# A change to a kernel

A Trainium2 kernel in Tile for eight cores. Each change is traced through the code before it is run; then its result is given, and at the end why.

## The inputs

From the reference program:

~~~python
kernel_name = 'mk_xattn_ffn_d1_seqx_r8_701e8e'
~~~

The reference program's inputs, by name, type and shape, before any split over the cores:

~~~text
x: bfloat16 [4, 256, 256]
ctx_2048: bfloat16 [4, 256, 256]
mask_BxS2_ff1: bfloat16 [4, 256]
L0_xattn_Wq: bfloat16 [256, 256]
L0_xattn_bq: bfloat16 [256]
L0_xattn_Wk: bfloat16 [256, 256]
L0_xattn_bk: bfloat16 [256]
L0_xattn_Wv: bfloat16 [256, 256]
L0_xattn_bv: bfloat16 [256]
L0_xattn_Wqf: bfloat16 [64, 16]
L0_xattn_Wkf: bfloat16 [64, 16]
L0_xattn_Wo: bfloat16 [256, 256]
L0_xattn_bo: bfloat16 [256]
L0_ffn_gate_w: bfloat16 [256, 8]
L0_ffn_w1: bfloat16 [8, 256, 1024]
L0_ffn_b1: bfloat16 [8, 1024]
L0_ffn_w2: bfloat16 [8, 1024, 256]
L0_ffn_b2: bfloat16 [8, 256]
L0_ffn_wd: bfloat16 [8, 256, 32]
L0_ffn_wu: bfloat16 [8, 32, 256]
L0_ffn_sw1: bfloat16 [256, 1024]
L0_ffn_sb1: bfloat16 [1024]
L0_ffn_sw2: bfloat16 [1024, 256]
L0_ffn_sb2: bfloat16 [256]
L0_ffn_swd: bfloat16 [256, 32]
L0_ffn_swu: bfloat16 [32, 256]
~~~

## The kernel

This version passes the check below. Lines that stand in the diff are not repeated here, as marked.

~~~python
import numpy as np
import ml_dtypes
from concourse import mybir
F32 = mybir.dt.float32
BF = mybir.dt.bfloat16
ALU = mybir.AluOpType
ACT = mybir.ActivationFunctionType
ALL = ("core_a", "core_b", "hbm")
PAIR = ("core_a", "core_b")
GROUPS = [list(range(8))]
CAP = 160
NS = 2 * CAP
NA = 128
NB = NS - NA
def input_shard_spec():
    spec = {
        "x": (PAIR, "hbm", None),
        "ctx_2048": (PAIR, None, None),
        "mask_BxS2_ff1": (PAIR, None),
    }
    for n in ("w1", "w2", "wd", "wu"):
        spec["L0_ffn_" + n] = (ALL, None, None)
    for n in ("b1", "b2"):
        spec["L0_ffn_" + n] = (ALL, None)
    return spec
# ... lines 26 to 33 stand in the diff
    tri = (p[:, None] <= p[None, :]).astype(np.float64)
    iota = np.broadcast_to(np.arange(NS)[None, :] - CAP, (128, NS))
    return np.concatenate([center[0:128], center[128:256], tri, iota], axis=1).astype(ml_dtypes.bfloat16)
def kernel(tc, ins, outs):
    nc = tc.nc
    W = {k.replace("L0_xattn_", "").replace("L0_ffn_", ""): v for k, v in ins.items()}
    ca_d = nc.inline_tensor(_const_a(), name="cst_a")
    cb_d = nc.inline_tensor(_const_b(), name="cst_b")
    with tc.sbuf_pool(name="sb", bufs=1) as sb, tc.psum_pool(name="psp", bufs=8) as pp:
        def T(shape, dt, name):
            return sb.tile(shape, dt, name=name)
        comm = dict(
            every=T([128, 8, 256], BF, "every"),
            oh=T([128, 8, 2], BF, "oh"),
            rsall=T([128, 8, 1], F32, "rsall"),
            sown=T([128, 8, 1], F32, "sown"),
            yA=T([128, 8, 256], BF, "yAall"),
            yB=T([128, 8, 256], BF, "yBall"),
# ... lines 52 to 62 stand in the diff
        cc.remote_dma_broadcast_einops(dst[:], src[:], remote_sem=cc.sems[sem], **kw)
# ... lines 64 to 83 stand in the diff
    wk = T([128, 2, 256], BF, "wk")
# ... lines 85 to 92 stand in the diff
    boc = T([128, 2], BF, "boc")
    msk = T([128, 2], BF, "msk")
    gw = T([128, 2, 8], BF, "gw")
    w1 = T([128, 2, 1024], BF, "w1")
    w2 = T([128, 8, 256], BF, "w2")
    wd = T([128, 2, 32], BF, "wd")
    wu = T([32, 256], BF, "wu")
    b1 = T([1, 1024], BF, "b1")
    b2 = T([1, 256], BF, "b2")
    sw1 = T([128, 2, 1024], BF, "sw1")
    sw2 = T([128, 8, 256], BF, "sw2")
    swd = T([128, 2, 32], BF, "swd")
    swu = T([32, 256], BF, "swu")
    sb1 = T([1, 1024], BF, "sb1")
    sb2 = T([1, 256], BF, "sb2")
    def two(a):
        return a.rearrange("(t p) d -> p t d", p=128)
# ... lines 110 to 450 stand in the diff
~~~

## The check

Each version is built for the chip and then run in the instruction-level simulator with its race detector on. The run must end, and the outputs must be finite and agree with the reference within bounds. A version can fail by a data race, a semaphore race, a deadlock, NaN or inf, wrong values, a read of memory that it has not written, or a refusal by the build. The simulator fills memory that was never written with NaN and refuses most reads of bytes that still belong to an earlier tile. Tile gives a tile its slot at its first write; tiles of one tag take their slots in the order in which the code first writes them, while other ready work may be reordered; a deadlock over slots is found when the kernel is built.

## Change 1, to the kernel above

~~~diff
--- before.py
+++ after.py
@@ -26,8 +26,7 @@
 def _const_a():
     p = np.arange(128)
     ident = np.eye(128)
-    mask8 = (p[:, None] // 16 == np.arange(8)[None, :]).astype(np.float64)
-    return np.concatenate([ident, mask8], axis=1).astype(ml_dtypes.bfloat16)
+    return ident.astype(ml_dtypes.bfloat16)
 def _const_b():
     p = np.arange(128)
     center = np.concatenate([np.eye(256) - 1.0 / 256, np.full((256, 1), 1.0 / 256)], axis=1)
@@ -52,11 +51,16 @@
             yC=T([64, 8, 256], BF, "yCall"),
             ofull=T([128, 8, 256], BF, "ofull"),
         )
-        with tc.collective(replica_groups=GROUPS, shared_outs=[v[:] for v in comm.values()], sems=8) as cc:
+        ET = mybir.EngineType
+        with (
+            tc.collective(replica_groups=GROUPS, shared_outs=[v[:] for v in comm.values()], sems=8) as cc,
+            tc.manual_schedule(engines={ET.PE, ET.Activation, ET.DVE, ET.Pool, ET.SP}),
+        ):
             _body(tc, nc, ins, outs[0], W, ca_d, cb_d, sb, pp, T, comm, cc)
 def _body(tc, nc, ins, out, W, ca_d, cb_d, sb, pp, T, comm, cc):
     every, oh, rsall, sown = comm["every"], comm["oh"], comm["rsall"], comm["sown"]
     yAall, yBall, yCall, ofull = comm["yA"], comm["yB"], comm["yC"], comm["ofull"]
+    PE, DVE, SC, PL = nc.tensor, nc.vector, nc.scalar, nc.gpsimd
     def ps(name, dt=F32):
         return pp.tile([128, 512 if dt == F32 else 1024], dt, tag="ps", name=name)
     def bcast(sem, dst, src, **kw):
@@ -64,20 +68,7 @@
         cc.wait_inc(cc.sems[sem], 16, acquire=[dst[:]])
     AG = dict(repeat="R p f -> S p R f")
     A2A = dict(rearrange="R p S f -> S p R f")
-    warm = T([128, 512], BF, "warm")
-    nc.vector.memset(warm[:], 0.0)
-    eps = T([128, 1], F32, "eps")
-    nc.gpsimd.memset(eps[:], 1e-5)
-    one32 = T([1, 128], F32, "one32")
-    nc.gpsimd.memset(one32[:], 1.0)
-    eps8 = T([1, 256], F32, "eps8")
-    nc.gpsimd.memset(eps8[:], 1e-8)
-    scr = T([128, 2], F32, "scr")
-    nc.scalar.activation(out=scr[:, 0:1], in_=eps[:], func=ACT.Sqrt)
-    wm = ps("warm_ps")
-    for _ in range(6):
-        nc.tensor.matmul(wm[:], lhsT=warm[:, 0:128], rhs=warm[:], start=True, stop=True)
-    ca = T([128, 136], BF, "ca")
+    ident = T([128, 128], BF, "ident")
     cb = T([128, 514 + 128 + NS], BF, "cb")
     ctx = T([128, 2, 256], BF, "ctx")
     x = T([128, 256], BF, "x")
@@ -85,8 +76,7 @@
     wq = T([128, 2, 256], BF, "wq")
     wv = T([128, 2, 256], BF, "wv")
     wo = T([128, 2, 256], BF, "wo")
-    wkf = T([64, 16], BF, "wkf")
-    wqf = T([64, 16], BF, "wqf")
+    wf = T([64, 2, 16], BF, "wf")
     bk = T([128, 2], BF, "bk")
     bq = T([128, 2], BF, "bq")
     bv = T([1, 256], BF, "bv")
@@ -110,341 +100,379 @@
     def col(a):
         return a.rearrange("(t p) -> p t", p=128)
     for o, i in (
-        (ca, ca_d[:, :]),
-        (ctx, two(ins["ctx_2048"][0, :, :])),
-        (wk, two(W["Wk"][:, :])),
-        (x, ins["x"][0, :, :]),
-        (wv, two(W["Wv"][:, :])),
-        (wq, two(W["Wq"][:, :])),
-        (bv, W["bv"][:].unsqueeze(0)),
-        (wo, two(W["Wo"][:, :])),
-        (cb, cb_d[:, :]),
-        (sw1, two(W["sw1"][:, :])),
-        (sb1, W["sb1"][:].unsqueeze(0)),
-        (swd, two(W["swd"][:, :])),
-        (w1, two(W["w1"][0, :, :])),
-        (sw2, two(W["sw2"][:, :])),
-        (w2, two(W["w2"][0, :, :])),
+        (ident[:], ca_d[:, :]),
+        (ctx[:], two(ins["ctx_2048"][0, :, :])),
+        (wk[:], two(W["Wk"][:, :])),
+        (x[:], ins["x"][0, :, :]),
+        (wv[:], two(W["Wv"][:, :])),
+        (wq[:], two(W["Wq"][:, :])),
+        (bv[:], W["bv"][:].unsqueeze(0)),
+        (wo[:], two(W["Wo"][:, :])),
+        (cb[:], cb_d[:, :]),
+        (sw1[:], two(W["sw1"][:, :])),
+        (sb1[:], W["sb1"][:].unsqueeze(0)),
+        (swd[:], two(W["swd"][:, :])),
+        (w1[:], two(W["w1"][0, :, :])),
+        (sw2[:], two(W["sw2"][:, :])),
+        (w2[:], two(W["w2"][0, :, :])),
     ):
-        nc.sync.dma_start(out=o[:], in_=i)
+        nc.sync.dma_start(out=o, in_=i)
+    warm = T([128, 512], BF, "warm")
+    DVE.memset(warm[:], 0.0)
+    eps = T([128, 1], F32, "eps")
+    PL.memset(eps[:], 1e-5)
     for o, i in (
-        (wkf, W["Wkf"][:, :]),
-        (wqf, W["Wqf"][:, :]),
-        (bk, col(W["bk"][:])),
-        (msk, col(ins["mask_BxS2_ff1"][0, :])),
-        (bq, col(W["bq"][:])),
-        (boc, col(W["bo"][:])),
-        (gw, two(W["gate_w"][:, :])),
-        (swu, W["swu"][:, :]),
-        (sb2, W["sb2"][:].unsqueeze(0)),
-        (b1, W["b1"][0, :].unsqueeze(0)),
-        (wd, two(W["wd"][0, :, :])),
-        (wu, W["wu"][0, :, :]),
-        (b2, W["b2"][0, :].unsqueeze(0)),
+        (wf[:, 0, :], W["Wkf"][:, :]),
+        (wf[:, 1, :], W["Wqf"][:, :]),
+        (bk[:], col(W["bk"][:])),
+        (msk[:], col(ins["mask_BxS2_ff1"][0, :])),
+        (bq[:], col(W["bq"][:])),
+        (boc[:], col(W["bo"][:])),
+        (gw[:], two(W["gate_w"][:, :])),
     ):
-        nc.gpsimd.dma_start(out=o[:], in_=i)
-    ident = ca[:, 0:128]
-    mask8 = ca[:, 128:136]
+        PL.dma_start(out=o, in_=i)
+    scr = T([128, 2], F32, "scr")
+    SC.activation(out=scr[:, 0:1], in_=eps[:], func=ACT.Sqrt)
+    wm = ps("warm_ps")
+    def fill(n, cols=512):
+        for _ in range(n):
+            PE.matmul(wm[:, 0:cols], lhsT=warm[:, 0:128], rhs=warm[:, 0:cols], start=True, stop=True)
+    Z = T([64, 2, 8, 128], BF, "Z")
+    DVE.memset(Z[:], 0.0)
+    ones = T([128, 320], BF, "ones")
+    DVE.memset(ones[:], 1.0)
+    ebase = T([128, 8], F32, "ebase")
+    DVE.memset(ebase[:], float(np.e))
+    one32 = T([1, 128], F32, "one32")
+    DVE.memset(one32[:], 1.0)
+    eps8 = T([1, 16, 17], F32, "eps8")
+    DVE.memset(eps8[:], 0.0)
+    DVE.memset(eps8[:, :, 16:17], 1e-8)
+    fill(5)
     cen = [cb[:, 0:257], cb[:, 257:514]]
     tri = cb[:, 514:642]
     iota = cb[:, 642:642 + NS]
-    ones = T([128, 256], BF, "ones")
-    nc.vector.memset(ones[:], 1.0)
-    kvhi = T([128, 8, 2, 2, 16], BF, "kvhi")
-    nc.vector.memset(kvhi[:], 0.0)
-    kvlo = T([128, 8, 2, 2, 16], BF, "kvlo")
-    nc.vector.memset(kvlo[:], 0.0)
-    ebase = T([128, 8], F32, "ebase")
-    nc.vector.memset(ebase[:], float(np.e))
-    def on(eng, o, i):
-        if eng == "v":
-            nc.vector.tensor_copy(out=o, in_=i)
-        else:
-            nc.scalar.copy(out=o, in_=i)
-    def transpose_w(w, name, eng):
+    def tpose4(w, name):
         t = ps("tp_" + name, BF)
         for a in range(2):
             for b in range(2):
-                nc.tensor.transpose(t[:, b * 256 + a * 128:b * 256 + a * 128 + 128], w[:, a, b * 128:(b + 1) * 128], ident)
+                PE.transpose(t[:, b * 256 + a * 128:b * 256 + a * 128 + 128], w[:, a, b * 128:(b + 1) * 128], ident[:])
         o = T([128, 2, 256], BF, "T_" + name)
-        on(eng, o[:], t[:, 0:512].rearrange("p (a b) -> p a b", a=2))
+        DVE.tensor_copy(out=o[:], in_=t[:, 0:512].rearrange("p (a b) -> p a b", a=2))
         return o
-    def blockdiag(wf, name):
-        t = ps("bdp_" + name)
-        rep = T([64, 8, 16], BF, "rep_" + name)
-        nc.vector.tensor_copy(out=rep[:], in_=wf[:, :].unsqueeze(1).to_broadcast([64, 8, 16]))
-        nc.tensor.matmul(t[:, 0:64], lhsT=rep[:].rearrange("p a b -> p (a b)"), rhs=ident[0:64, 0:64], start=True, stop=True)
-        o = T([128, 8, 64], BF, "bd_" + name)
-        nc.vector.tensor_tensor(
-            out=o[:],
-            in0=t[:, 0:64].unsqueeze(1).to_broadcast([128, 8, 64]),
-            in1=mask8.unsqueeze(2).to_broadcast([128, 8, 64]),
-            op=ALU.mult,
-        )
-        return o[:].rearrange("p a b -> p (a b)")
-    def transpose_act(src, name, eng):
+    def tpose2(src, name):
         t = ps("tp_" + name, BF)
         for i in range(2):
-            nc.tensor.transpose(t[:, i * 128:(i + 1) * 128], src[:, i * 128:(i + 1) * 128], ident)
+            PE.transpose(t[:, i * 128:(i + 1) * 128], src[:, i * 128:(i + 1) * 128], ident[:])
         o = T([128, 2, 128], BF, "T_" + name)
-        on(eng, o[:], t[:, 0:256].rearrange("p (a b) -> p a b", a=2))
+        DVE.tensor_copy(out=o[:], in_=t[:, 0:256].rearrange("p (a b) -> p a b", a=2))
         return o
-    ctxT = transpose_w(ctx, "ctx", "s")
-    wkT = transpose_w(wk, "wk", "v")
-    bdk = blockdiag(wkf, "k")
+    def blockdiag(k):
+        zf = Z[:, k].rearrange("p a b -> p (a b)")
+        diag = zf[:, 0:1008].rearrange("p (a b) -> p a b", b=144)[:, :, 0:16]
+        DVE.tensor_copy(out=diag, in_=wf[:, k, :].unsqueeze(1).to_broadcast([64, 7, 16]))
+        DVE.tensor_copy(out=Z[:, k, 7, 112:128], in_=wf[:, k, :])
+        t = ps("bd_ps")
+        for h in range(8):
+            PE.matmul(t[:, h * 64:(h + 1) * 64], lhsT=Z[:, k, h, :], rhs=ident[0:64, 0:64], start=True, stop=True)
+        o = T([128, 512], BF, "bd%d" % k)
+        SC.copy(out=o[:], in_=t[:])
+        return o
+    def stats(src, name):
+        st = T([128, 6], F32, name + "_st")
+        DVE.bn_stats(out=st[:], in_=src)
+        mv = T([128, 2], F32, name + "_mv")
+        DVE.bn_aggr(out=mv[:], in_=st[:])
+        sd = T([128, 1], F32, name + "_sd")
+        SC.activation(out=sd[:], in_=mv[:, 1:2], func=ACT.Sqrt, bias=eps[:])
+        rs = T([128, 1], F32, name + "_rs")
+        return mv, sd, rs
+    ctxT = tpose4(ctx, "ctx")
+    wkT = tpose4(wk, "wk")
+    bdk = blockdiag(0)
     kT = T([128, 2, 256], BF, "kT")
+    kt = [ps("kt0"), ps("kt1")]
     for o in range(2):
-        t = ps("kt_ps")
         for i in range(2):
-            nc.tensor.matmul(t[:, 0:256], lhsT=wkT[:, i, o * 128:(o + 1) * 128], rhs=ctxT[:, i, :], start=i == 0, stop=i == 1)
-        if o:
-            nc.vector.tensor_scalar(out=kT[:, o, :], in0=t[:, 0:256], scalar1=bk[:, 1:2], scalar2=None, op0=ALU.add)
+            PE.matmul(kt[o][:, 0:256], lhsT=wkT[:, i, o * 128:(o + 1) * 128], rhs=ctxT[:, i, :], start=i == 0, stop=i == 1)
+    SC.activation(out=kT[:, 0, :], in_=kt[0][:, 0:256], func=ACT.Identity, bias=bk[:, 0:1])
+    DVE.tensor_scalar(out=kT[:, 1, :], in0=kt[1][:, 0:256], scalar1=bk[:, 1:2], scalar2=None, op0=ALU.add)
+    wvT = tpose4(wv, "wv")
+    mv1, sd1, rs1 = stats(x[:], "ln1")
+    msk32 = T([128, 2], F32, "msk32")
+    PL.tensor_copy(out=msk32[:], in_=msk[:])
+    vext = T([128, 2, 16, 17], BF, "vext")
+    PL.tensor_copy(out=vext[:, :, :, 16], in_=msk[:].unsqueeze(2).to_broadcast([128, 2, 16]))
+    kp = T([128, 2, 1024], BF, "kp")
+    def keyfeat(n, g, eng):
+        t = ps("kp_ps")
+        PE.matmul(t[:], lhsT=kT[:, g, n * 128:(n + 1) * 128], rhs=bdk[:], start=True, stop=True)
+        o = kp[:, n, g * 512:(g + 1) * 512]
+        if eng is SC:
+            SC.activation(out=o, in_=t[:], func=ACT.Relu)
         else:
-            nc.scalar.activation(out=kT[:, o, :], in_=t[:, 0:256], func=ACT.Identity, bias=bk[:, 0:1])
-    def layernorm_stats(src, name):
-        st = T([128, 6], F32, name + "_st")
-        nc.vector.bn_stats(out=st[:], in_=src)
-        mv = T([128, 2], F32, name + "_mv")
-        nc.vector.bn_aggr(out=mv[:], in_=st[:])
-        sd = T([128, 1], F32, name + "_sd")
-        nc.scalar.activation(out=sd[:], in_=mv[:, 1:2], func=ACT.Sqrt, bias=eps[:])
-        rs = T([128, 1], F32, name + "_rs")
-        nc.vector.reciprocal(out=rs[:], in_=sd[:])
-        return mv, rs, sd
-    mv1, rs1, _ = layernorm_stats(x[:], "ln1")
+            DVE.tensor_scalar(out=o, in0=t[:], scalar1=0.0, scalar2=None, op0=ALU.max)
+    keyfeat(0, 0, SC)
+    DVE.reciprocal(out=rs1[:], in_=sd1[:])
     xn = T([128, 256], BF, "xn")
-    nc.vector.tensor_scalar(out=xn[:], in0=x[:], scalar1=mv1[:, 0:1], scalar2=rs1[:], op0=ALU.subtract, op1=ALU.mult)
-    kp = T([128, 2, 1024], BF, "kp")
-    for n in range(2):
-        for g in range(2):
-            t = ps("kp_ps")
-            nc.tensor.matmul(t[:], lhsT=kT[:, g, n * 128:(n + 1) * 128], rhs=bdk, start=True, stop=True)
-            o = kp[:, n, g * 512:(g + 1) * 512]
-            if g == 0:
-                nc.scalar.activation(out=o, in_=t[:], func=ACT.Relu)
-            else:
-                nc.vector.tensor_scalar(out=o, in0=t[:], scalar1=0.0, scalar2=None, op0=ALU.max)
-    wvT = transpose_w(wv, "wv", "s")
-    vext = T([128, 2, 8, 64], BF, "vext")
-    msk32 = T([128, 2], F32, "msk32")
-    nc.gpsimd.tensor_copy(out=msk32[:], in_=msk[:])
+    DVE.tensor_scalar(out=xn[:], in0=x[:], scalar1=mv1[:, 0:1], scalar2=rs1[:], op0=ALU.subtract, op1=ALU.mult)
+    keyfeat(1, 0, SC)
+    keyfeat(0, 1, DVE)
+    keyfeat(1, 1, SC)
+    xnT = tpose2(xn, "xn")
     for n in range(2):
         t = ps("v_ps")
         o = t[:, 0:256]
-        nc.tensor.matmul(o, lhsT=ones[0:1, 0:128], rhs=bv[:], start=True, stop=False)
+        PE.matmul(o, lhsT=ones[0:1, 0:128], rhs=bv[:], start=True, stop=False)
         for i in range(2):
-            nc.tensor.matmul(o, lhsT=ctxT[:, i, n * 128:(n + 1) * 128], rhs=wvT[:, i, :], start=False, stop=i == 1)
-        nc.gpsimd.tensor_copy(out=vext[:, n, :, 32:64], in_=msk[:, n:n + 1].unsqueeze(2).to_broadcast([128, 8, 32]))
-        vin = o.rearrange("p (a b) -> p a b", a=8)
+            PE.matmul(o, lhsT=ctxT[:, i, n * 128:(n + 1) * 128], rhs=wvT[:, i, :], start=False, stop=i == 1)
+        vin = o.rearrange("p (a b) -> p a b", a=16)
         if n:
-            nc.vector.tensor_scalar(out=vext[:, n, :, 0:32], in0=vin, scalar1=msk[:, n:n + 1], scalar2=None, op0=ALU.mult)
+            SC.activation(out=vext[:, n, :, 0:16], in_=vin, func=ACT.Copy, scale=msk32[:, n:n + 1])
         else:
-            nc.scalar.activation(out=vext[:, n, :, 0:32], in_=vin, func=ACT.Copy, scale=msk32[:, n:n + 1])
-    wqT = transpose_w(wq, "wq", "s")
-    bdq = blockdiag(wqf, "q")
-    xnT = transpose_act(xn, "xn", "v")
+            DVE.tensor_scalar(out=vext[:, n, :, 0:16], in0=vin, scalar1=msk32[:, n:n + 1], scalar2=None, op0=ALU.mult)
+    kv = [ps("kv0"), ps("kv1")]
+    kvhi = T([128, 2, 136], BF, "kvhi")
+    kvlo = T([128, 2, 136], BF, "kvlo")
+    for b in range(2):
+        for j in range(4):
+            p = b * 4 + j
+            for n in range(2):
+                PE.matmul(kv[b][:, j * 34:(j + 1) * 34], lhsT=kp[:, n, p * 128:(p + 1) * 128], rhs=vext[:, n, 2 * p:2 * p + 2, :].rearrange("p a b -> p (a b)"), start=n == 0, stop=n == 1)
+        SC.copy(out=kvhi[:, b, :], in_=kv[b][:, 0:136])
+        DVE.tensor_tensor(out=kvlo[:, b, :], in0=kv[b][:, 0:136], in1=kvhi[:, b, :], op=ALU.subtract)
+    wqT = tpose4(wq, "wq")
+    bdq = blockdiag(1)
     qT = T([128, 2, 128], BF, "qT")
+    qt = [ps("qt0"), ps("qt1")]
     for o in range(2):
-        t = ps("qt_ps")
         for i in range(2):
-            nc.tensor.matmul(t[:, 0:128], lhsT=wqT[:, i, o * 128:(o + 1) * 128], rhs=xnT[:, i, :], start=i == 0, stop=i == 1)
-        if o:
-            nc.vector.tensor_scalar(out=qT[:, o, :], in0=t[:, 0:128], scalar1=bq[:, 1:2], scalar2=None, op0=ALU.add)
-        else:
-            nc.scalar.activation(out=qT[:, o, :], in_=t[:, 0:128], func=ACT.Identity, bias=bq[:, 0:1])
-    kv_ps = ps("kv_ps")
-    for p in range(8):
-        for n in range(2):
-            nc.tensor.matmul(kv_ps[:, p * 64:(p + 1) * 64], lhsT=kp[:, n, p * 128:(p + 1) * 128], rhs=vext[:, n, p, :], start=n == 0, stop=n == 1)
-    kvv = kv_ps[:].rearrange("p (a h e) -> p a h e", h=2, e=16)
-    hiv = kvhi[:].rearrange("p a n h e -> p (a n) h e")
-    lov = kvlo[:].rearrange("p a n h e -> p (a n) h e")
-    for hh in range(2):
-        rows = slice(64 * hh, 64 * hh + 64)
-        nc.scalar.copy(out=hiv[rows, :, hh, :], in_=kvv[rows, :, hh, :])
-        nc.vector.tensor_tensor(out=lov[rows, :, hh, :], in0=kvv[rows, :, hh, :], in1=hiv[rows, :, hh, :], op=ALU.subtract)
+            PE.matmul(qt[o][:, 0:128], lhsT=wqT[:, i, o * 128:(o + 1) * 128], rhs=xnT[:, i, :], start=i == 0, stop=i == 1)
+    SC.activation(out=qT[:, 0, :], in_=qt[0][:, 0:128], func=ACT.Identity, bias=bq[:, 0:1])
+    DVE.tensor_scalar(out=qT[:, 1, :], in0=qt[1][:, 0:128], scalar1=bq[:, 1:2], scalar2=None, op0=ALU.add)
     qp = T([128, 8, 128], BF, "qp")
     for g in range(2):
         t = ps("qp_ps")
         for j in range(4):
-            nc.tensor.matmul(t[:, j * 128:(j + 1) * 128], lhsT=bdq[:, j * 128:(j + 1) * 128], rhs=qT[:, g, :], start=True, stop=True)
+            PE.matmul(t[:, j * 128:(j + 1) * 128], lhsT=bdq[:, j * 128:(j + 1) * 128], rhs=qT[:, g, :], start=True, stop=True)
         o = qp[:, g * 4:(g + 1) * 4, :]
         i_ = t[:].rearrange("p (a b) -> p a b", a=4)
         if g == 0:
-            nc.scalar.activation(out=o, in_=i_, func=ACT.Relu)
+            SC.activation(out=o, in_=i_, func=ACT.Relu)
         else:
-            nc.vector.tensor_scalar(out=o, in0=i_, scalar1=0.0, scalar2=None, op0=ALU.max)
-    num_ps = ps("num_ps")
-    den_ps = ps("den_ps")
-    nc.tensor.matmul(den_ps[:, 0:256], lhsT=one32[:], rhs=eps8[:], start=True, stop=False)
-    for k, t in ((1, den_ps), (0, num_ps)):
-        for kvx in (kvhi, kvlo):
-            for p in range(8):
-                g, j = p // 4, p % 4
-                nc.tensor.matmul(t[j * 32:(j + 1) * 32, g * 128:(g + 1) * 128], lhsT=kvx[:, p, k].rearrange("p h e -> p (h e)"), rhs=qp[:, p, :], start=k == 0 and kvx is kvhi and g == 0, stop=kvx is kvlo and g == 1, tile_position=(0, j * 32))
-    xT = transpose_act(x, "xT", "v")
+            DVE.tensor_scalar(out=o, in0=i_, scalar1=0.0, scalar2=None, op0=ALU.max)
+    id32 = T([128, 128], F32, "id32")
+    PL.tensor_copy(out=id32[:], in_=ident[:])
+    xT = tpose2(x, "xT")
     woT = T([128, 2, 257], BF, "woTc")
     for g in range(2):
         t = ps("wo_ps")
         for o in range(2):
-            nc.tensor.matmul(t[:, 0:257], lhsT=wo[:, o, g * 128:(g + 1) * 128], rhs=cen[o], start=o == 0, stop=o == 1)
-        on("s" if g else "v", woT[:, g, :], t[:, 0:257])
+            PE.matmul(t[:, 0:257], lhsT=wo[:, o, g * 128:(g + 1) * 128], rhs=cen[o], start=o == 0, stop=o == 1)
+        SC.copy(out=woT[:, g, :], in_=t[:, 0:257])
     gwc_ps = ps("gwc_ps")
     for i in range(2):
         for o in range(2):
-            nc.tensor.matmul(gwc_ps[:, i * 8:(i + 1) * 8], lhsT=cen[o][:, i * 128:(i + 1) * 128], rhs=gw[:, o, :], start=o == 0, stop=o == 1)
+            PE.matmul(gwc_ps[:, i * 8:(i + 1) * 8], lhsT=cen[o][:, i * 128:(i + 1) * 128], rhs=gw[:, o, :], start=o == 0, stop=o == 1)
     gwhl = T([128, 2, 16], BF, "gwhl")
     gwv = gwc_ps[:, 0:16].rearrange("p (a b) -> p a b", a=2)
-    nc.vector.tensor_copy(out=gwhl[:, :, 0:8], in_=gwv)
-    nc.vector.tensor_tensor(out=gwhl[:, :, 8:16], in0=gwv, in1=gwhl[:, :, 0:8], op=ALU.subtract)
+    DVE.tensor_copy(out=gwhl[:, :, 0:8], in_=gwv)
+    DVE.tensor_tensor(out=gwhl[:, :, 8:16], in0=gwv, in1=gwhl[:, :, 0:8], op=ALU.subtract)
+    num_ps = ps("num_ps")
+    PE.matmul(num_ps[:, 0:272], lhsT=one32[:], rhs=eps8[:].rearrange("p a b -> p (a b)"), start=True, stop=False)
+    for b in range(2):
+        for kvx in (kvhi, kvlo):
+            for j in range(4):
+                for hh in range(2):
+                    p = b * 4 + j
+                    rows = slice(64 * hh, 64 * hh + 64)
+                    c = (2 * p + hh) * 17
+                    PE.matmul(num_ps[:, c:c + 17], lhsT=qp[rows, p, :], rhs=kvx[rows, b, j * 34 + hh * 17:j * 34 + hh * 17 + 17], start=False, stop=b + j + hh == 5 and kvx is kvlo)
     g2_ps = ps("g2_ps")
     for i in range(2):
         for k in range(2):
             for o in range(2):
-                nc.tensor.matmul(g2_ps[:, i * 8:(i + 1) * 8], lhsT=wo[:, o, i * 128:(i + 1) * 128], rhs=gwhl[:, o, k * 8:(k + 1) * 8], start=k + o == 0, stop=k + o == 2)
+                PE.matmul(g2_ps[:, i * 8:(i + 1) * 8], lhsT=wo[:, o, i * 128:(i + 1) * 128], rhs=gwhl[:, o, k * 8:(k + 1) * 8], start=k + o == 0, stop=k + o == 2)
     g2 = T([128, 16], F32, "g2")
-    nc.vector.tensor_copy(out=g2[:], in_=g2_ps[:, 0:16])
+    SC.copy(out=g2[:], in_=g2_ps[:, 0:16])
     lg_ps = ps("lg_ps")
     x1_ps = ps("x1_ps")
     for i in range(2):
+        PE.matmul(x1_ps[:, 0:257], lhsT=xT[:, i, :], rhs=cen[i], start=i == 0, stop=False)
+        PE.matmul(x1_ps[:, 0:257], lhsT=boc[:, i:i + 1].to_broadcast([128, 128]), rhs=cen[i], start=False, stop=False)
+    for i in range(2):
         for k in range(2):
-            nc.tensor.matmul(lg_ps[:, 0:8], lhsT=xT[:, i, :], rhs=gwhl[:, i, k * 8:(k + 1) * 8], start=i + k == 0, stop=False)
-            nc.tensor.matmul(lg_ps[:, 0:8], lhsT=boc[:, i:i + 1].to_broadcast([128, 128]), rhs=gwhl[:, i, k * 8:(k + 1) * 8], start=False, stop=False)
+            PE.matmul(lg_ps[:, 0:8], lhsT=xT[:, i, :], rhs=gwhl[:, i, k * 8:(k + 1) * 8], start=i + k == 0, stop=False)
+            PE.matmul(lg_ps[:, 0:8], lhsT=boc[:, i:i + 1].to_broadcast([128, 128]), rhs=gwhl[:, i, k * 8:(k + 1) * 8], start=False, stop=False)
+    numv = num_ps[:, 0:272].rearrange("p (h c) -> p h c", c=17)
+    rden = T([128, 16], F32, "rden")
+    DVE.reciprocal(out=rden[:], in_=numv[:, :, 16])
+    attn = T([128, 2, 128], F32, "attn")
+    attnT = T([128, 2, 128], BF, "attnT")
+    attnT32 = T([128, 2, 128], F32, "attnT32")
+    at = []
+    for g in range(2):
+        DVE.tensor_tensor(out=attn[:, g, :].rearrange("p (h c) -> p h c", c=16), in0=numv[:, 8 * g:8 * g + 8, 0:16], in1=rden[:, 8 * g:8 * g + 8].unsqueeze(2).to_broadcast([128, 8, 16]), op=ALU.mult)
+        t = ps("at_ps")
+        PE.transpose(t[:, 0:128], attn[:, g, :], id32[:])
+        at.append(t)
+    SC.copy(out=attnT[:, 0, :], in_=at[0][:, 0:128])
+    DVE.tensor_copy(out=attnT[:, 1, :], in_=at[1][:, 0:128])
+    for g in range(2):
+        PE.matmul(x1_ps[:, 0:257], lhsT=attnT[:, g, :], rhs=woT[:, g, :], start=False, stop=g == 1)
+    DVE.tensor_copy(out=attnT32[:, 0, :], in_=at[0][:, 0:128])
+    SC.copy(out=attnT32[:, 1, :], in_=at[1][:, 0:128])
     for i in range(2):
-        nc.tensor.matmul(x1_ps[:, 0:257], lhsT=xT[:, i, :], rhs=cen[i], start=i == 0, stop=False)
-        nc.tensor.matmul(x1_ps[:, 0:257], lhsT=boc[:, i:i + 1].to_broadcast([128, 128]), rhs=cen[i], start=False, stop=False)
-    rden = T([128, 256], F32, "rden")
-    nc.vector.reciprocal(out=rden[:], in_=den_ps[:, 0:256])
-    attn32 = T([128, 2, 128], F32, "attn32")
-    nc.vector.tensor_tensor(out=attn32[:].rearrange("p a b -> p (a b)"), in0=num_ps[:, 0:256], in1=rden[:], op=ALU.mult)
-    attnT = T([128, 2, 128], BF, "attnT")
-    nc.vector.tensor_copy(out=attnT[:], in_=attn32[:])
-    for i in range(2):
-        nc.tensor.matmul(lg_ps[:, 0:8], lhsT=attn32[:, i, :], rhs=g2[:, i * 8:(i + 1) * 8], start=False, stop=i == 1)
-    for g in range(2):
-        nc.tensor.matmul(x1_ps[:, 0:257], lhsT=attnT[:, g, :], rhs=woT[:, g, :], start=False, stop=g == 1)
+        PE.matmul(lg_ps[:, 0:8], lhsT=attnT32[:, i, :], rhs=g2[:, i * 8:(i + 1) * 8], start=False, stop=i == 1)
     xc = T([128, 256], BF, "xc")
-    nc.scalar.copy(out=xc[:], in_=x1_ps[:, 0:256])
+    SC.copy(out=xc[:], in_=x1_ps[:, 0:256])
     bcast(0, every, xc, **AG)
     mx = T([128, 8], F32, "mx")
-    nc.vector.max(out=mx[:], in_=lg_ps[:, 0:8])
+    DVE.max(out=mx[:], in_=lg_ps[:, 0:8])
     pay = T([128, 8, 2], BF, "pay")
     for k in range(2):
-        nc.vector.tensor_scalar(out=pay[:, :, k], in0=lg_ps[:, 0:8], scalar1=mx[:, k:k + 1], scalar2=None, op0=ALU.is_equal)
+        DVE.tensor_scalar(out=pay[:, :, k], in0=lg_ps[:, 0:8], scalar1=mx[:, k:k + 1], scalar2=None, op0=ALU.is_equal)
     bcast(1, oh, pay, **A2A)
-    mv2, rs2, sd2 = layernorm_stats(x1_ps[:, 0:256], "ln2")
+    mv2, sd2, rs2 = stats(x1_ps[:, 0:256], "ln2")
+    DVE.reciprocal(out=rs2[:], in_=sd2[:])
     bcast(2, rsall, rs2, **AG)
-    nc.scalar.activation(out=scr[:, 1:2], in_=sd2[:], func=ACT.Gelu)
-    cum_ps = ps("cum_ps")
-    ohf = oh[:].rearrange("p r k -> p (r k)")
-    nc.tensor.matmul(cum_ps[:, 0:16], lhsT=tri, rhs=ohf, start=True, stop=False)
-    for d in range(1, 8):
-        nc.tensor.matmul(cum_ps[:, 2 * d:16], lhsT=ones[:, 0:128], rhs=ohf[:, 0:16 - 2 * d], start=False, stop=d == 7)
-    ko = T([128, 8, 2], F32, "ko")
-    cumv = cum_ps[:, 0:16].rearrange("p (r k) -> p r k", k=2)
-    nc.vector.scalar_tensor_tensor(out=ko[:], in0=cumv, scalar=float(CAP), in1=oh[:], op0=ALU.is_le, op1=ALU.mult)
-    wc = T([128, 8, 2], F32, "wcum")
-    nc.vector.tensor_tensor(out=wc[:], in0=cumv, in1=ko[:], op=ALU.mult)
-    s1 = T([128, 8], F32, "s1")
-    nc.vector.scalar_tensor_tensor(out=s1[:], in0=ko[:, :, 1], scalar=float(CAP), in1=wc[:, :, 0], op0=ALU.mult, op1=ALU.add)
-    s2 = T([128, 8, 1], F32, "s2")
-    nc.vector.scalar_tensor_tensor(out=s2[:, :, 0], in0=s1[:], scalar=-float(CAP + 1), in1=wc[:, :, 1], op0=ALU.add, op1=ALU.add)
-    bcast(3, sown, s2, **A2A)
-    PM = T([128, 8, NS], BF, "PM")
-    xd = T([128, 2, NS], BF, "xd")
-    for o, n in ((0, NA), (NA, NB)):
-        t = [ps("xd_ps0"), ps("xd_ps1")]
-        for r in range(8):
-            nc.vector.tensor_scalar(out=PM[:, r, o:o + n], in0=iota[:, o:o + n], scalar1=s2[:, r, :], scalar2=rsall[:, r, :], op0=ALU.is_equal, op1=ALU.mult)
-            for f in range(2):
-                nc.tensor.matmul(t[f][:, 0:n], lhsT=every[:, r, f * 128:(f + 1) * 128], rhs=PM[:, r, o:o + n], start=r == 0, stop=r == 7)
-        nc.vector.tensor_copy(out=xd[:, 0, o:o + n], in_=t[0][:, 0:n])
-        nc.scalar.copy(out=xd[:, 1, o:o + n], in_=t[1][:, 0:n])
-    ySB = {}
-    for o, n, grp in ((0, NA, 4), (NA, NB, 2)):
-        h = T([128, 8, n], BF, "h%d" % o)
-        for q in range(8 // grp):
-            t = ps("h_ps")
-            for j in range(grp):
-                i = q * grp + j
-                nc.tensor.matmul(t[:, j * n:(j + 1) * n], lhsT=b1[:, i * 128:(i + 1) * 128], rhs=ones[0:1, 0:n], start=j == 0, stop=False)
-            for j in range(grp):
-                i = q * grp + j
-                for c in range(2):
-                    nc.tensor.matmul(t[:, j * n:(j + 1) * n], lhsT=w1[:, c, i * 128:(i + 1) * 128], rhs=xd[:, c, o:o + n], start=False, stop=j == grp - 1 and c == 1)
-            nc.scalar.activation(out=h[:, q * grp:(q + 1) * grp, :], in_=t[:, 0:grp * n].rearrange("p (a b) -> p a b", a=grp), func=ACT.Gelu)
-        t = ps("hd_ps")
-        for c in range(2):
-            nc.tensor.matmul(t[0:32, 0:n], lhsT=wd[:, c, :], rhs=xd[:, c, o:o + n], start=c == 0, stop=c == 1)
-        hd = T([32, n], BF, "hd%d" % o)
-        nc.scalar.activation(out=hd[:], in_=t[0:32, 0:n], func=ACT.Gelu)
-        for k, (so, m) in enumerate([(0, 128)] if o == 0 else [(0, 128), (128, 64)]):
-            name = "ABC"[(o > 0) + k]
-            t = ps("y_ps")
-            d = t[0:m, 0:256]
-            nc.tensor.matmul(d, lhsT=ones[0:1, 0:m], rhs=b2[:], start=True, stop=False)
-            for i in range(8):
-                nc.tensor.matmul(d, lhsT=h[:, i, so:so + m], rhs=w2[:, i, :], start=False, stop=False)
-            nc.tensor.matmul(d, lhsT=hd[:, so:so + m], rhs=wu[:], start=False, stop=True)
-            y = T([m, 256], BF, "y" + name)
-            nc.vector.tensor_copy(out=y[:], in_=d)
-            bcast(4 + (o > 0) + k, comm["y" + name], y, **AG)
-    x1 = T([128, 256], F32, "x1")
-    mcol = T([128, 1], F32, "mcol")
-    nc.vector.tensor_copy(out=mcol[:], in_=x1_ps[:, 256:257])
-    nc.vector.tensor_scalar(out=x1[:], in0=x1_ps[:, 0:256], scalar1=mcol[:], scalar2=None, op0=ALU.add)
+    SC.activation(out=scr[:, 1:2], in_=sd2[:], func=ACT.Gelu)
+    for o, i in (
+        (swu[:], W["swu"][:, :]),
+        (sb2[:], W["sb2"][:].unsqueeze(0)),
+        (b1[:], W["b1"][0, :].unsqueeze(0)),
+        (wd[:], two(W["wd"][0, :, :])),
+        (wu[:], W["wu"][0, :, :]),
+        (b2[:], W["b2"][0, :].unsqueeze(0)),
+    ):
+        nc.sync.dma_start(out=o, in_=i)
     xn2 = T([128, 256], BF, "xn2")
-    nc.vector.tensor_scalar(out=xn2[:], in0=x1_ps[:, 0:256], scalar1=rs2[:], scalar2=None, op0=ALU.mult)
-    xn2T = transpose_act(xn2, "xn2", "v")
+    DVE.tensor_scalar(out=xn2[:], in0=x1_ps[:, 0:256], scalar1=rs2[:], scalar2=None, op0=ALU.mult)
+    xn2T = tpose2(xn2, "xn2")
     hs = T([128, 8, 128], BF, "hs")
     for q in range(2):
         t = ps("hs_ps")
         for j in range(4):
             i = q * 4 + j
-            nc.tensor.matmul(t[:, j * 128:(j + 1) * 128], lhsT=sb1[:, i * 128:(i + 1) * 128], rhs=ones[0:1, 0:128], start=j == 0, stop=False)
+            PE.matmul(t[:, j * 128:(j + 1) * 128], lhsT=sb1[:, i * 128:(i + 1) * 128], rhs=ones[0:1, 0:128], start=j == 0, stop=False)
         for j in range(4):
             i = q * 4 + j
             for c in range(2):
-                nc.tensor.matmul(t[:, j * 128:(j + 1) * 128], lhsT=sw1[:, c, i * 128:(i + 1) * 128], rhs=xn2T[:, c, :], start=False, stop=j == 3 and c == 1)
-        nc.scalar.activation(out=hs[:, q * 4:(q + 1) * 4, :], in_=t[:].rearrange("p (a b) -> p a b", a=4), func=ACT.Gelu)
-    t = ps("hsd_ps")
+                PE.matmul(t[:, j * 128:(j + 1) * 128], lhsT=sw1[:, c, i * 128:(i + 1) * 128], rhs=xn2T[:, c, :], start=False, stop=j == 3 and c == 1)
+        SC.activation(out=hs[:, q * 4:(q + 1) * 4, :], in_=t[:].rearrange("p (a b) -> p a b", a=4), func=ACT.Gelu)
+    hsd_ps = ps("hsd_ps")
     for c in range(2):
-        nc.tensor.matmul(t[0:32, 0:128], lhsT=swd[:, c, :], rhs=xn2T[:, c, :], start=c == 0, stop=c == 1)
+        PE.matmul(hsd_ps[0:32, 0:128], lhsT=swd[:, c, :], rhs=xn2T[:, c, :], start=c == 0, stop=c == 1)
     hsd = T([32, 128], BF, "hsd")
-    nc.scalar.activation(out=hsd[:], in_=t[0:32, 0:128], func=ACT.Gelu)
+    SC.activation(out=hsd[:], in_=hsd_ps[0:32, 0:128], func=ACT.Gelu)
+    cum_ps = ps("cum_ps")
+    ohf = oh[:].rearrange("p r k -> p (r k)")
+    PE.matmul(cum_ps[:, 0:16], lhsT=tri, rhs=ohf, start=True, stop=False)
+    for d in range(1, 8):
+        PE.matmul(cum_ps[:, 2 * d:16], lhsT=ones[:, 0:128], rhs=ohf[:, 0:16 - 2 * d], start=False, stop=d == 7)
     sh_ps = ps("sh_ps")
-    nc.tensor.matmul(sh_ps[:, 0:256], lhsT=ones[0:1, 0:128], rhs=sb2[:], start=True, stop=False)
+    PE.matmul(sh_ps[:, 0:256], lhsT=ones[0:1, 0:128], rhs=sb2[:], start=True, stop=False)
     for i in range(8):
-        nc.tensor.matmul(sh_ps[:, 0:256], lhsT=hs[:, i, :], rhs=sw2[:, i, :], start=False, stop=False)
-    nc.tensor.matmul(sh_ps[:, 0:256], lhsT=hsd[:], rhs=swu[:], start=False, stop=True)
+        PE.matmul(sh_ps[:, 0:256], lhsT=hs[:, i, :], rhs=sw2[:, i, :], start=False, stop=False)
+    PE.matmul(sh_ps[:, 0:256], lhsT=hsd[:], rhs=swu[:], start=False, stop=True)
+    ko = T([128, 8, 2], F32, "ko")
+    cumv = cum_ps[:, 0:16].rearrange("p (r k) -> p r k", k=2)
+    DVE.scalar_tensor_tensor(out=ko[:], in0=cumv, scalar=float(CAP), in1=oh[:], op0=ALU.is_le, op1=ALU.mult)
+    wc = T([128, 8, 2], F32, "wcum")
+    DVE.tensor_tensor(out=wc[:], in0=cumv, in1=ko[:], op=ALU.mult)
+    s1 = T([128, 8], F32, "s1")
+    DVE.scalar_tensor_tensor(out=s1[:], in0=ko[:, :, 1], scalar=float(CAP), in1=wc[:, :, 0], op0=ALU.mult, op1=ALU.add)
+    s2 = T([128, 8, 1], F32, "s2")
+    DVE.scalar_tensor_tensor(out=s2[:, :, 0], in0=s1[:], scalar=-float(CAP + 1), in1=wc[:, :, 1], op0=ALU.add, op1=ALU.add)
+    bcast(3, sown, s2, **A2A)
+    PM = T([128, 8, NS], BF, "PM")
+    xd = T([128, 2, NS], BF, "xd")
+    xd_ps = [ps("xd_ps0"), ps("xd_ps1")]
+    order = [0, 1, 5, 2, 3, 6, 4, 7]
+    for k, r in enumerate(order):
+        eng = PL if r >= 5 else DVE
+        eng.tensor_scalar(out=PM[:, r, :], in0=iota, scalar1=s2[:, r, :], scalar2=rsall[:, r, :], op0=ALU.is_equal, op1=ALU.mult)
+        for f in range(2):
+            PE.matmul(xd_ps[f][:, 0:NS], lhsT=every[:, r, f * 128:(f + 1) * 128], rhs=PM[:, r, :], start=k == 0, stop=k == 7)
+    DVE.tensor_copy(out=xd[:, 0, :], in_=xd_ps[0][:, 0:NS])
+    SC.copy(out=xd[:, 1, :], in_=xd_ps[1][:, 0:NS])
+    dl = T([128, 8], F32, "dl")
+    DVE.tensor_scalar(out=dl[:], in0=lg_ps[:, 0:8], scalar1=mx[:, 0:1], scalar2=rs2[:], op0=ALU.subtract, op1=ALU.mult)
+    ex = T([128, 8], F32, "ex")
+    PL.tensor_tensor(out=ex[:], in0=ebase[:], in1=dl[:], op=ALU.pow)
+    mcol = T([128, 1], F32, "mcol")
+    DVE.tensor_copy(out=mcol[:], in_=x1_ps[:, 256:257])
+    x1 = T([128, 256], F32, "x1")
+    DVE.tensor_scalar(out=x1[:], in0=x1_ps[:, 0:256], scalar1=mcol[:], scalar2=None, op0=ALU.add)
     base = T([128, 256], F32, "base")
-    nc.vector.scalar_tensor_tensor(out=base[:], in0=sh_ps[:, 0:256], scalar=0.2, in1=x1[:], op0=ALU.mult, op1=ALU.add)
-    dl = T([128, 8], F32, "dl")
-    nc.vector.tensor_scalar(out=dl[:], in0=lg_ps[:, 0:8], scalar1=mx[:, 0:1], scalar2=rs2[:], op0=ALU.subtract, op1=ALU.mult)
-    ex = T([128, 8], F32, "ex")
-    nc.gpsimd.tensor_tensor(out=ex[:], in0=ebase[:], in1=dl[:], op=ALU.pow)
+    DVE.scalar_tensor_tensor(out=base[:], in0=sh_ps[:, 0:256], scalar=0.2, in1=x1[:], op0=ALU.mult, op1=ALU.add)
     sx = T([128, 1], F32, "sx")
-    nc.vector.reduce_sum(out=sx[:], in_=ex[:], axis=mybir.AxisListType.X)
+    DVE.reduce_sum(out=sx[:], in_=ex[:], axis=mybir.AxisListType.X)
     rsx = T([128, 1], F32, "rsx")
-    nc.vector.reciprocal(out=rsx[:], in_=sx[:])
+    DVE.reciprocal(out=rsx[:], in_=sx[:])
     pr = T([128, 8], F32, "pr")
-    nc.vector.tensor_scalar(out=pr[:], in0=ex[:], scalar1=rsx[:], scalar2=None, op0=ALU.mult)
+    DVE.tensor_scalar(out=pr[:], in0=ex[:], scalar1=rsx[:], scalar2=None, op0=ALU.mult)
     P = T([128, 8, NS], BF, "P")
-    for e in range(8):
-        nc.vector.tensor_scalar(out=P[:, e, :], in0=iota, scalar1=sown[:, e, :], scalar2=pr[:, e:e + 1], op0=ALU.is_equal, op1=ALU.mult)
-    PT = []
-    for k, (o, n) in enumerate(((0, 128), (128, 128), (256, 64))):
+    def retmat(es):
+        for e in es:
+            DVE.tensor_scalar(out=P[:, e, :], in0=iota, scalar1=sown[:, e, :], scalar2=pr[:, e:e + 1], op0=ALU.is_equal, op1=ALU.mult)
+    PT = {}
+    def rettrans(k, o, n):
         t = ps("pt_ps", BF)
         for e in range(8):
-            nc.tensor.transpose(t[0:n, e * 128:(e + 1) * 128], P[:, e, o:o + n], ident)
+            PE.transpose(t[0:n, e * 128:(e + 1) * 128], P[:, e, o:o + n], ident[:])
         d = T([n, 8, 128], BF, "PT%d" % k)
-        nc.vector.tensor_copy(out=d[:].rearrange("p a b -> p (a b)"), in_=t[0:n, :])
-        PT.append(d)
+        DVE.tensor_copy(out=d[:].rearrange("p a b -> p (a b)"), in_=t[0:n, :])
+        PT[k] = d
+    hd = T([32, NS], BF, "hd")
+    hsb = [T([128, 8, NA], BF, "hA"), T([128, 8, NB], BF, "hB")]
+    GR = [(0, NA, 4), (NA, NB, 2)]
+    def up(gi, q):
+        o, n, grp = GR[gi]
+        t = ps("h_ps")
+        for j in range(grp):
+            i = q * grp + j
+            PE.matmul(t[:, j * n:(j + 1) * n], lhsT=b1[:, i * 128:(i + 1) * 128], rhs=ones[0:1, 0:n], start=j == 0, stop=False)
+        for j in range(grp):
+            i = q * grp + j
+            for c in range(2):
+                PE.matmul(t[:, j * n:(j + 1) * n], lhsT=w1[:, c, i * 128:(i + 1) * 128], rhs=xd[:, c, o:o + n], start=False, stop=j == grp - 1 and c == 1)
+        SC.activation(out=hsb[gi][:, q * grp:(q + 1) * grp, :], in_=t[:, 0:grp * n].rearrange("p (a b) -> p a b", a=grp), func=ACT.Gelu)
+    def down(name, m):
+        gi = int(name != "A")
+        so = 128 if name == "C" else 0
+        t = ps("y_ps")
+        d = t[0:m, 0:256]
+        PE.matmul(d, lhsT=ones[0:1, 0:m], rhs=b2[:], start=True, stop=False)
+        PE.matmul(d, lhsT=hd[:, GR[gi][0] + so:GR[gi][0] + so + m], rhs=wu[:], start=False, stop=False)
+        for i in range(8):
+            PE.matmul(d, lhsT=hsb[gi][:, i, so:so + m], rhs=w2[:, i, :], start=False, stop=i == 7)
+        y = T([m, 256], BF, "y" + name)
+        DVE.tensor_copy(out=y[:], in_=d)
+        bcast(4 + "ABC".index(name), comm["y" + name], y, **AG)
+    up(0, 0)
+    hd_ps = ps("hd_ps")
+    for c in range(2):
+        PE.matmul(hd_ps[0:32, 0:NS], lhsT=wd[:, c, :], rhs=xd[:, c, :], start=c == 0, stop=c == 1)
+    up(0, 1)
+    SC.activation(out=hd[:], in_=hd_ps[0:32, 0:NS], func=ACT.Gelu)
+    retmat(range(0, 3))
+    up(1, 0)
+    up(1, 1)
+    down("A", 128)
+    retmat(range(3, 8))
+    up(1, 2)
+    up(1, 3)
+    rettrans(0, 0, 128)
+    down("B", 128)
+    down("C", 64)
+    rettrans(1, 128, 128)
+    rettrans(2, 256, 64)
     c_ps = ps("c_ps")
     for k, src in enumerate((yAall, yBall, yCall)):
         for e in range(8):
-            nc.tensor.matmul(c_ps[:, 0:256], lhsT=PT[k][:, e, :], rhs=src[:, e, :], start=k + e == 0, stop=k == 2 and e == 7)
+            PE.matmul(c_ps[:, 0:256], lhsT=PT[k][:, e, :], rhs=src[:, e, :], start=k + e == 0, stop=k == 2 and e == 7)
     fin = T([128, 256], BF, "fin")
-    nc.vector.tensor_tensor(out=fin[:], in0=c_ps[:, 0:256], in1=base[:], op=ALU.add)
+    DVE.tensor_tensor(out=fin[:], in0=c_ps[:, 0:256], in1=base[:], op=ALU.add)
     bcast(7, ofull, fin, **AG)
     nc.sync.dma_start(out=out[:, :, :].flatten().rearrange("(r p f) -> p r f", r=8, p=128), in_=ofull[:])
~~~

### Trace

1. Hunks in order.
 - `_const_a` drops `mask8`, so `cst_a` becomes [128,128]; `ca` [128,136] becomes `ident`.
 - `tc.manual_schedule(...)` is added for five engines, with the aliases `PE, DVE, SC, PL`.
 - `wkf` and `wqf` merge into `wf` [64,2,16].
 - The DMA lists now take full access patterns, and six loads move to a later `nc.sync` list.
 - New SBUF tiles include `Z`, `id32`, `attn`, `attnT32`, `eps8` [1,16,17], `vext` [128,2,16,17] and `kvhi`/`kvlo` [128,2,136]. `den_ps` goes; its column joins `num_ps`.
 - `num_ps` is produced row-token first, with operands sliced `rows = slice(64 * hh, 64 * hh + 64)`, then transposed.
 - Routing uses one `xd_ps` pair of 320 columns, with PM split between `PL` and `DVE`. The FFN becomes `up`/`down`, and the tail is reordered.
 - Semaphore indices stay 0 to 7.

2. Names. Does anything still use `mask8`, `ca`, `wkf` or `wqf`? `blockdiag(k)` reads `wf[:, k, :]`, filled by `(wf[:, 0, :], W["Wkf"][:, :])` and its twin. `ident` is loaded whole by `(ident[:], ca_d[:, :])`, shapes 128x128 on both sides. The late loads `swu, sb2, b1, wd, wu, b2` stand before `hs` and `up`, their first readers. No stale name remains.

3. Block diagonal. `zf[:, 0:1008]` viewed with b=144 has 7 rows, and row h starts at 144h = 128h + 16h. h=0 writes Z[0, 0:16], h=3 starts at 432 = Z[3, 48], h=6 at 864 = Z[6, 96]. h=7 is written by `Z[:, k, 7, 112:128]`. The rest is zero from `DVE.memset(Z[:], 0.0)`. The matmul gives rows 16h..16h+15 of columns 64h..64h+63, the former masked form. K is 64 from partition 0 for every h, so all eight share one row tile. Values hold.

4. KV product. For p=0, `kp[:, n, 0:128]` against `vext[:, n, 0:2, :]` gives 34 columns at 0. For p=7 (b=1, j=3) the columns are 102:136 of `kv[1]`. Columns 0:136 are fully written before `SC.copy(out=kvhi[:, b, :], ...)`. A later `start` clears the bits of the bank, but earlier groups have both their matmuls done, so nothing is lost. Column 16 of each head in `vext` comes from the `PL.tensor_copy` of `msk`, columns 0:16 from `SC` and `DVE`. All bytes are written. Cross-head blocks are finite and are not selected later.

5. `num_ps` accounting. The seed matmul is `lhsT=one32[:]`, K=1, 272 columns, `start=True`; `eps8` is 0 with 1e-8 in column 16. Later matmuls have `start=False` and add. c = (2p+hh)*17: p=0, hh=0 gives 0:17; p=0, hh=1 gives 17:34; p=3, hh=1 gives 119:136; p=7, hh=1 gives 255:272. `stop` asks b+j+hh == 5 with `kvlo`, met only by b=1, j=3, hh=1, the last. The arithmetic is right: each head is its 64 features times its own KV block.

6. Where in the array do those matmuls run? The issue order is hh=0 with `qp[0:64, p, :]` and `kvx[0:64, ...]`, then hh=1 with `qp[64:128, p, :]` and `kvx[64:128, ...]`. The Trainium skill's TensorE page says that the row position follows the operands' start partition in SBUF. So hh=0 sits on rows 0-63 and hh=1 on rows 64-127, two disjoint row tiles. Both write all 128 output partitions of the one `num_ps` bank, 17 columns each.

7. Does anything order the pair? Columns differ, so there is no address overlap, but the PSUM page of the Trainium skill says that different row tiles may not access the same bank at the same time and that software must synchronise them. It reports error 1004 from 4 columns per matmul; here there are 17. Both instructions are on PE, where dependencies within one engine give queue order only, and that does not separate row tiles that run concurrently. No semaphore, drain or other-engine step stands between `hh` 0 and 1, and both read tiles already complete. `manual_schedule` fixes order, not separation. This stays open through all 32 matmuls: b=0, `kvhi`, j=0 first, b=1, `kvlo`, j=3 last.

8. Do the other short-K matmuls share this? The seed has K=1 at row 0, then hh=0 at rows 0-63 overlaps its row group. `ones[0:1]` bias matmuls and `hd` with K=32 start at partition 0 and are followed by K=128 matmuls, which cover every row, so the tiles overlap. The removed code used K=128 with zero-padded `kvhi` and column tiles at `tile_position=(0, j * 32)`, which are different column tiles on disjoint partitions. Only the new loop puts disjoint row tiles in one bank.

9. PSUM slots, 8 of tag `ps`. Is a cycle possible? `wm` has no use after `fill(5)`. Around attention the live tiles are `num_ps`, `g2_ps`, `lg_ps`, `x1_ps` and two `at_ps`: six. Before `xd`: `lg_ps`, `x1_ps`, `sh_ps`, `cum_ps` and the `xd_ps` pair: six. `lg_ps`, `x1_ps` and `sh_ps` are freed by `dl`, `x1` and `base`, issued on `DVE` before `retmat`. In `down`, `y_ps` waits for reads of earlier tiles, and these all precede it. No cycle shows. The engine on which `cc.wait_inc` waits is not printed.

10. Transposes and the gate. `PE.transpose(t[:, 0:128], attn[:, g, :], id32[:])` is fp32 in, fp32 PSUM out; `id32` is copied from `ident` on `PL`, SBUF to SBUF. `at[0]` is read by `SC` then `DVE`, `at[1]` by `DVE` then `SC`; same-bank accesses from two engines are serialised. `attnT32` feeds `lg_ps` against fp32 `g2`. The `lg_ps` and `x1_ps` groups interleave but lie in separate banks.

11. Routing and FFN. `order` is a permutation of 0..7; `start=k == 0`, `stop=k == 7`. `PL` takes r = 5, 6, 7 with SBUF operands only. `xd_ps` spans 320 of 512 columns. `up(1, q)`: 2*192 = 384 columns; `up(0, q)`: 512. `down("C", 64)`: `hd[:, 256:320]`, `hsb[1][:, i, 128:192]`. `down("B", 128)`: `hd[:, 128:256]`. `rettrans` covers 0:128, 128:256, 256:320. Indices agree.

12. Weighing. Values, slots and names close. The fault met first is step 7: 17-column writes from row tiles 0 and 64 into one bank with nothing between them, on every schedule since PE order is fixed. The forecast is a PSUM bank conflict reported as a data race; the remaining doubt is whether the detector models row tiles.

Verdict before the run: it fails with a data race (chance of passing: 27 in 100).

### Result

The version failed with a data race.

~~~text
concourse.bass_interp.WorkerRaceCondition: Worker process crashed during simulation: 1 (exit code 1), 2 (exit code 1), 3 (exit code 1), 4 (exit code 1), 5 (exit code 1), 6 (exit code 1), 7 (exit code 1), 8 (exit code 1)
Worker 1 raised bass_rust.PsumBankConflict: PSUM bank conflict (core 0): PE WRITE(num_ps_360) and the earlier PE WRITE(num_ps_360) both use PSUM bank 6, partitions 0-31, and nothing orders them: the earlier instruction is PE instruction #185 and engine PE is only synchronized with PE instructions through #154. PSUM collision: two Tensor Engine matmuls from different row tiles (stationary operands at SBUF partitions 0 and 64, tiling mode 64x128) write the same PSUM bank quadrant (partitions 0-127 and 0-127) without ordering. The PE array runs different row tiles of one tiling mode concurrently; [cut]
Prior Instruction I-362 :  PE Matmult out=[dt.float32@num_ps_360_set:[[512, 128], [1, 17]]] in=[dt.bfloat16@kvhi_272_set:[[272, 64], [1, 17]], dt.bfloat16@qp_323_set:[[1024, 64], [1, 128]]] start_tensor_calc=False stop_tensor_calc=False tile_size=(64, 128) tile_position=(0, 0) ldweights=False  layer=timed_kernel
Current Instruction I-363 :  PE Matmult out=[dt.float32@num_ps_360_set+17:[[512, 128], [1, 17]]] in=[dt.bfloat16@kvhi_272_set+17425:[[272, 64], [1, 17]], dt.bfloat16@qp_323_set+65536:[[1024, 64], [1, 128]]] start_tensor_calc=False stop_tensor_calc=False tile_size=(64, 128) tile_position=(64, 0) ldweights=False  layer=timed_kernel
Prior Instruction Traceback:
File "kernel.py", line 59, in kernel
_body(tc, nc, ins, outs[0], W, ca_d, cb_d, sb, pp, T, comm, cc)
File "kernel.py", line 290, in _body
PE.matmul(num_ps[:, c:c + 17], lhsT=qp[rows, p, :], rhs=kvx[rows, b, j * 34 + hh * 17:j * 34 + hh * 17 + 17], start=False, stop=b + j + hh == 5 and kvx is kvlo)
Current Instruction Traceb
~~~

## Trying a fix

Step 7 of the trace found this fault. I-362 (`tile_position=(0, 0)`) and I-363 (`tile_position=(64, 0)`), tiling mode 64x128, both write `num_ps_360`, bank 6. Zeroed cross-head blocks allow one K=128 matmul per `p`, removing the row tiles in the only loop affected.

~~~diff
--- before.py
+++ after.py
@@ -235,4 +235,6 @@
     kvhi = T([128, 2, 136], BF, "kvhi")
     kvlo = T([128, 2, 136], BF, "kvlo")
+    DVE.memset(kvhi[:], 0.0)
+    DVE.memset(kvlo[:], 0.0)
     for b in range(2):
         for j in range(4):
@@ -240,6 +242,11 @@
             for n in range(2):
                 PE.matmul(kv[b][:, j * 34:(j + 1) * 34], lhsT=kp[:, n, p * 128:(p + 1) * 128], rhs=vext[:, n, 2 * p:2 * p + 2, :].rearrange("p a b -> p (a b)"), start=n == 0, stop=n == 1)
-        SC.copy(out=kvhi[:, b, :], in_=kv[b][:, 0:136])
-        DVE.tensor_tensor(out=kvlo[:, b, :], in0=kv[b][:, 0:136], in1=kvhi[:, b, :], op=ALU.subtract)
+        for hh in range(2):
+            rows = slice(64 * hh, 64 * hh + 64)
+            kvv = kv[b][rows, 0:136].rearrange("p (j h c) -> p j h c", h=2, c=17)[:, :, hh, :]
+            hiv = kvhi[rows, b, :].rearrange("p (j h c) -> p j h c", h=2, c=17)[:, :, hh, :]
+            lov = kvlo[rows, b, :].rearrange("p (j h c) -> p j h c", h=2, c=17)[:, :, hh, :]
+            SC.copy(out=hiv, in_=kvv)
+            DVE.tensor_tensor(out=lov, in0=kvv, in1=hiv, op=ALU.subtract)
     wqT = tpose4(wq, "wq")
     bdq = blockdiag(1)
@@ -284,9 +291,6 @@
         for kvx in (kvhi, kvlo):
             for j in range(4):
-                for hh in range(2):
-                    p = b * 4 + j
-                    rows = slice(64 * hh, 64 * hh + 64)
-                    c = (2 * p + hh) * 17
-                    PE.matmul(num_ps[:, c:c + 17], lhsT=qp[rows, p, :], rhs=kvx[rows, b, j * 34 + hh * 17:j * 34 + hh * 17 + 17], start=False, stop=b + j + hh == 5 and kvx is kvlo)
+                p = b * 4 + j
+                PE.matmul(num_ps[:, p * 34:(p + 1) * 34], lhsT=qp[:, p, :], rhs=kvx[:, b, j * 34:(j + 1) * 34], start=False, stop=b + j == 4 and kvx is kvlo)
     g2_ps = ps("g2_ps")
     for i in range(2):
~~~

Every product now spans all 128 rows, so no disjoint row tiles write the bank. Zeros from the two memsets make the K=128 sum equal each head's 64-row sum; `p` = 7 ends at column 272, and `stop` falls on `b` = 1, `j` = 3 with `kvlo`. No PSUM slot is added, and memsets and half-row copies overlap in tracked tiles. The remaining risk is a later fault that the crash hid, in routing or the reordered tail. Chance of passing: 80 in 100.

The patched version passed the check.

The pass confirms that full-height operands remove the disjoint row tiles from `num_ps`, and that the zeroed blocks keep the values within bounds; the patched version was not run on a chip. It cures the fault. It gives up the 64-row matmul operands and adds two memsets and half-row copies. "one K=128 matmul per `p`" is false: `for kvx in (kvhi, kvlo)` issues two, 16 in all.

## Why change 1 failed

The deciding rule is on the PSUM page of the Trainium skill: different row tiles may not access one bank at the same time, and software must keep them apart. Before the change every product took all 128 partitions, `qp[:, p, :]` against a zero-padded `kvx[:, p, k]`, so the products had a single row tile.

The hazard is real on a chip: that page measured error 1004 from four fp32 columns per matmul. This kernel on a chip: not run.

The trace in hindsight. The forecast was right. Step 7 decided it, on step 6's row tiles, and 2*2*4*2 gives its 32 matmuls.

Step 2 is false in "before `hs` and `up`, their first readers": `hs` reads none of the six late loads. `sh_ps` first reads `sb2` and `swu`, `up` reads `b1`, `hd_ps` reads `wd`, and `down` reads `b2` and `wu`. All still come after the loads.

The result settles step 12's doubt whether the detector models row tiles. Step 9's doubt about the engine of `cc.wait_inc` is closed by a settled fact: by default it executes nothing and holds no engine.

To carry over. When a change slices matmul operands to start at different SBUF partitions, check that matmuls from different row tiles of one tiling mode never write the same PSUM bank quadrant without ordering, even in disjoint columns, because TensorE queue order does not separate them.
